# A change to a kernel

A Trainium2 kernel in Tile for eight cores. Each change is traced through the code before it is run; then its result is given, and at the end why.

## The inputs

From the reference program:

~~~python
kernel_name = 'mk_xattn_seq_d1_seqx_r4_fa4a87'
_drawn_inputs = setup_float32
def setup_float32(seed: int=0):
    np.random.seed(seed)
    _w = jnp.asarray
    def _rec_inputs():
        import jax
        import jax.numpy as jnp
        _rk = jax.random.key(0)
        x = -0.000125 + 0.9999 * jax.random.normal(jax.random.fold_in(_rk, 1), (16, 128, 1024), jnp.float32)
        _lenS = 128 - jax.random.randint(jax.random.fold_in(_rk, 7), (16,), 0, max(1, 128 // 4) + 1, jnp.int32)
        _lenS2 = 128 - jax.random.randint(jax.random.fold_in(_rk, 8), (16,), 0, max(1, 128 // 4) + 1, jnp.int32)
        _ctx_4096P = jax.random.normal(jax.random.fold_in(_rk, 11), (16, 16, 1024), jnp.float32)
        _ctx_4096c = jax.random.dirichlet(jax.random.fold_in(_rk, 511), 0.3 * jnp.ones((16,), jnp.float32), (16, 128))
        _ctx_4096t = jnp.einsum('bsk,bkd->bsd', _ctx_4096c, _ctx_4096P)
        _ctx_4096t = _ctx_4096t * jax.lax.rsqrt(jnp.mean(jnp.square(_ctx_4096t)) + 1e-12) * 0.953939
        ctx_4096 = -1.52775e-05 + 0.999936 * (_ctx_4096t + 0.3 * jax.random.normal(jax.random.fold_in(_rk, 611), (16, 128, 1024), jnp.float32))
        return (x, ctx_4096)
    x, ctx_4096 = _rec_inputs()
    def _L0_xattn_setup():
        import jax, jax.numpy as jnp
        import numpy as np
        B, C, N, H = (16, 128, 1024, 8)
        key = jax.random.key(0)
        ks = jax.random.split(key, 10)
        s = 0.02
        return {'rgb_emb': jax.random.normal(ks[0], (B, C, N), jnp.float32), 'geo_emb': jax.random.normal(ks[1], (B, C, N), jnp.float32), 'wq_rgb': jax.random.normal(ks[2], (C, C), jnp.float32) * s, 'wk_rgb': jax.random.normal(ks[3], (C, C), jnp.float32) * s, 'wv_rgb': jax.random.normal(ks[4], (C, C), jnp.float32) * s, 'wq_point': jax.random.normal(ks[5], (C, C), jnp.float32) * s, 'wk_point': jax.random.normal(ks[6], (C, C), jnp.float32) * s, 'wv_point': jax.random.normal(ks[7], (C, C), jnp.float32) * s, 'proj_r2p': jax.random.normal(ks[8], (C, C), jnp.float32) * s, 'proj_p2r': jax.random.normal(ks[9], (C, C), jnp.float32) * s}
    _L0_xattn_all = _L0_xattn_setup()
    _L0_xattn_in = {k: v for k, v in _L0_xattn_all.items() if k in ('wq_rgb', 'wk_rgb', 'wv_rgb', 'wq_point', 'wk_point', 'wv_point', 'proj_r2p', 'proj_p2r')}
    del _L0_xattn_all
    return {'x': x, 'ctx_4096': ctx_4096, 'L0_xattn_wq_rgb': _L0_xattn_in['wq_rgb'], 'L0_xattn_wk_rgb': _L0_xattn_in['wk_rgb'], 'L0_xattn_wv_rgb': _L0_xattn_in['wv_rgb'], 'L0_xattn_wq_point': _L0_xattn_in['wq_point'], 'L0_xattn_wk_point': _L0_xattn_in['wk_point'], 'L0_xattn_wv_point': _L0_xattn_in['wv_point'], 'L0_xattn_proj_r2p': _L0_xattn_in['proj_r2p'], 'L0_xattn_proj_p2r': _L0_xattn_in['proj_p2r']}
def setup_float32(seed=0):
    import zlib
    import numpy as np
    out = dict(_drawn_inputs(seed))
    spreads = {}
    factors = {'L0_xattn_wq_rgb': 8.0,
     'L0_xattn_wk_rgb': 8.0,
     'L0_xattn_wv_rgb': 5.733,
     'L0_xattn_wq_point': 8.0,
     'L0_xattn_wk_point': 8.0,
     'L0_xattn_wv_point': 6.041,
     'L0_xattn_proj_r2p': 5.559,
     'L0_xattn_proj_p2r': 5.836}
    for name, (base, spread) in spreads.items():
        noise = np.random.default_rng([zlib.crc32(name.encode()), seed]).standard_normal(out[name].shape)
        drawn = base * np.exp(spread * noise) if base else spread * noise
        out[name] = jnp.asarray(drawn.astype(out[name].dtype))
    for name, factor in factors.items():
        out[name] = (out[name] * factor).astype(out[name].dtype)
    return out
def setup_inputs():
    return {k: jnp.asarray(v).astype(jnp.bfloat16) for k, v in setup_float32(0).items()}
~~~

## The kernel

This version passes the check below.

~~~python
import itertools
import concourse.bass as bass
import concourse.tile as tile
from concourse import mybir
from concourse.libnrt import PhysicalAddress, TRN2_NUM_CORES_PER_NODE
from concourse.replica_groups import get_dma_mask_from_physical, logical_to_physical_core_id
BF = mybir.dt.bfloat16
F32 = mybir.dt.float32
ACTF = mybir.ActivationFunctionType
ALU = mybir.AluOpType
AX = mybir.AxisListType
ENG = mybir.EngineType
C, N, D = 128, 1024, 16
NB = 2
HALF = 512
BIG = -(2.0 ** 100)
def input_shard_spec():
    return {
        "x": (("core_a", "core_b", "hbm"), None, None),
        "ctx_4096": (("core_a", "core_b", "hbm"), None, None),
    }
def kernel(tc, ins, outs):
    nc = tc.nc
    x, g, out = ins["x"], ins["ctx_4096"], outs[0]
    W = {k[len("L0_xattn_"):]: v for k, v in ins.items() if k.startswith("L0_xattn_")}
    sl = [slice(0, HALF), slice(HALF, N)]
    quads = [slice(32 * q, 32 * q + 32) for q in range(4)]
    with (
        tc.sbuf_pool(name="const", bufs=1) as cp,
        tc.sbuf_pool(name="data", bufs=1) as dp,
        tc.psum_pool(name="bank", bufs=1) as pp,
    ):
        recv = [[dp.tile([C, N], BF, name=f"recv{r}_{b}") for b in range(NB)] for r in range(1, 8)]
        flat_recv = [t for row in recv for t in row]
        xs = [dp.tile([C, N], BF, name=f"x{b}") for b in range(NB)]
        gs = [dp.tile([C, N], BF, name=f"g{b}") for b in range(NB)]
        ot = [[dp.tile([C, HALF], BF, name=f"o{b}_{h}") for h in range(2)] for b in range(NB)]
        wt = {k: cp.tile([C, C], BF, name=f"n_{k}") for k in
              ("wq_rgb", "wk_rgb", "wk_point", "wq_point", "proj_p2r", "proj_r2p", "wv_point", "wv_rgb")}
        ident = cp.tile([C, C], BF, name="ident")
        mask = cp.tile([C, 2 * D], BF, name="mask")
        mfull = cp.tile([C, C], BF, name="mfull")
        junk = cp.tile([C, HALF], BF, name="junk")
        QK = [cp.tile([C, C], BF, name=f"QK{i}") for i in range(2)]
        KQ = cp.tile([C, 2, C], BF, name="KQ")
        PT = cp.tile([C, 2, C], BF, name="PT")
        sums = ((0, 0), (0, 1), (1, 0))
        xg = {bh: cp.tile([C, HALF], BF, name=f"xg{bh[0]}{bh[1]}") for bh in sums}
        VT = cp.tile([C, 2, C], BF, name="VT")
        groups = [
            [(1, 0, 0)], [(2, 0, 0)], [(1, 0, 1)], [(4, 0, 0)], [(5, 0, 0), (6, 0, 0)], [(3, 0, 0), (4, 0, 1)],
            [(5, 0, 1), (7, 0, 0), (2, 0, 1)], [(3, 0, 1)], [(6, 0, 1)], [(7, 0, 1)],
            [(1, 1, 0)], [(2, 1, 0), (4, 1, 0), (1, 1, 1)], [(5, 1, 0), (6, 1, 0), (3, 1, 0)],
            [(4, 1, 1), (5, 1, 1), (7, 1, 0)], [(2, 1, 1), (3, 1, 1)], [(6, 1, 1)], [(7, 1, 1)],
        ]
        sem_of = {p: i for i, gr in enumerate(groups) for p in gr}
        uid = itertools.count()
        def bank(i, shape, dt=F32):
            return pp.tile(shape, dt, name=f"bank{next(uid)}", offset=i * 2048)
        def dcopy(dst, src):
            nc.vector.tensor_copy(dst, src)
        def acopy(dst, src):
            nc.scalar.copy(dst, src)
        class Batch:
            def __init__(self, b):
                self.b = b
                t = lambda shape, nm, dt=BF: dp.tile(shape, dt, name=f"{nm}_{b}")
                self.xT = [t([C, 4, C], f"xT{h}") for h in range(2)]
                self.gT = ([t([C, 4, C], f"gT{h}") for h in range(2)] if b else
                           [t([C, 4, 4, 32], f"gT{h}") for h in range(2)])
                self.M = t([C, C], "M")
                self.T = [t([C, C], f"T{i}") for i in range(2)]
                self.nm = [t([C, 1], f"nm{i}", F32) for i in range(2)]
                self.ssum = [t([C, 1], f"ss{i}", F32) for i in range(2)]
                self.rs = [t([C, 1], f"rs{i}", F32) for i in range(2)]
                self.A = [t([C, 2 * D], f"A{i}") for i in range(2)]
                self.At = [t([C, 2 * D], f"At{i}") for i in range(2)]
                self.B = [t([C, C], f"B{i}") for i in range(2)]
                self.V = [[t([C, HALF], f"V{i}{h}") for h in range(2)] for i in range(2)]
                self.po, self.po_bank, self.pc, self.addend = {}, {}, {}, {}
            def tr(self, which, lo, n, bk):
                src = (xs, gs)[which][self.b]
                p = bank(bk, [C, n, C], BF)
                for k in range(n):
                    nc.tensor.transpose(p[:, k, :], src[:, (lo + k) * C:(lo + k + 1) * C], ident[:])
                return p
            def tr_rows(self, which, lo, rows, bks, pre=0):
                src = (xs, gs)[which][self.b]
                nt = C // rows // len(bks)
                ps = [bank(bk, [C, nt, 2 * HALF], BF) for bk in bks]
                for k in range(-pre, 4):
                    for r in range(C // rows):
                        rs = slice(rows * r, rows * r + rows)
                        d, t = ((512, junk[rs, 0:C]) if k < 0 else
                                (k * rows, src[rs, (lo + k) * C:(lo + k + 1) * C]))
                        nc.tensor.transpose(ps[r // nt][:, r % nt, d:d + rows], t, ident[rs, rs])
                return [p[:, :, 0:4 * rows].rearrange("p r (k q) -> p k r q", q=rows) for p in ps]
            def mm_M(self, pms, lo, n):
                for p, cs in zip(pms, (slice(0, 80), slice(80, C))):
                    for k in range(lo, lo + n):
                        nc.tensor.matmul(p[:], lhsT=self.xT[k // 4][:, k % 4, :], rhs=self.gT[k // 4][:, k % 4, cs],
                                         start=(k == 0), stop=(k == 7))
            def mm_M2(self, pms, lo, n):
                for p, qs in zip(pms, (slice(0, 3), slice(3, 4))):
                    for k in range(lo, lo + n):
                        nc.tensor.matmul(p[:], lhsT=self.xT[k // 4][:, k % 4, :], rhs=self.gT[k // 4][:, qs, k % 4, :],
                                         start=(k == 0), stop=(k == 7))
            def mm_T(self, i, bk):
                p = bank(bk, [C, C])
                nc.tensor.matmul(p[:], lhsT=self.M[:], rhs=QK[i][:], start=True, stop=True)
                return p
            def mm_mask(self, bk):
                p = bank(bk, [C, 2 * D])
                nc.tensor.matmul(p[:], lhsT=ident[:], rhs=mask[:], start=True, stop=False)
                return p
            def mm_S(self, i, p, masked=True):
                for q in quads:
                    if not masked:
                        nc.tensor.matmul(p[q, :], lhsT=ident[:, q], rhs=mask[:], start=True, stop=False)
                    l, r = (self.T[0][:, q], KQ[:, 0, q]) if i == 0 else (KQ[:, 1, q], self.T[1][:, q])
                    nc.tensor.matmul(p[q, :], lhsT=l, rhs=r, start=False, stop=True)
            def rmax(self, i, p):
                nc.vector.tensor_reduce(out=self.nm[i][:], in_=p[:], axis=AX.X, op=ALU.max, negate=True)
            def exp(self, i, p):
                nc.scalar.activation(out=self.A[i][:], in_=p[:], func=ACTF.Exp, bias=self.nm[i][:],
                                     accum_out=self.ssum[i][:])
            def tA(self, i):
                nc.vector.transpose(self.At[i][:], self.A[i][:])
            def recip(self, i):
                nc.vector.reciprocal(self.rs[i][:], self.ssum[i][:])
            def mm_B(self, i, bk):
                p = bank(bk, [C, C])
                for q in quads:
                    nc.tensor.matmul(p[q, :], lhsT=self.At[i][q, :], rhs=PT[q, i, :], start=True, stop=True)
                return p
            def evB(self, i, p):
                if i == 0:
                    nc.vector.tensor_scalar_mul(self.B[0][:], p[:], self.rs[0][:])
                else:
                    nc.scalar.activation(out=self.B[1][:], in_=p[:], func=ACTF.Copy, scale=self.rs[1][:])
            def mm_V(self, i, h, bk, part=None, into=None):
                r_ = (part if isinstance(part, slice) else
                      slice(0, HALF) if part is None else slice(part * 256, part * 256 + 256))
                s_ = slice(h * HALF + r_.start, h * HALF + r_.stop)
                p = bank(bk, [C, s_.stop - s_.start]) if into is None else into
                dst = p[:] if into is None else p[:, r_]
                nc.tensor.matmul(dst, lhsT=VT[:, i, :], rhs=(gs, xs)[i][self.b][:, s_], start=True, stop=True)
                return p
            def evV(self, eng, i, h, p, part=None):
                s_ = (part if isinstance(part, slice) else
                      slice(0, HALF) if part is None else slice(part * 256, part * 256 + 256))
                eng(self.V[i][h][:, s_], p[:, s_] if p.shape[-1] == HALF else p[:])
            def piece(self, name, h, c0, c1, bk):
                self.pc[name] = (h, slice(c0, c1))
                self.po_bank[name] = bk
            def resid(self, name, bare_x=False):
                h, cs = self.pc[name]
                w = cs.stop - cs.start
                full = slice(h * HALF + cs.start, h * HALF + cs.stop)
                self.po[name] = bank(self.po_bank[name], [C, w])
                if (self.b, h) in sums:
                    srcs = (xg[self.b, h][:, cs],)
                elif bare_x:
                    srcs, self.addend[name] = (gs[self.b][:, full],), xs[self.b][:, full]
                else:
                    srcs = (xs[self.b][:, full], gs[self.b][:, full])
                for i, src in enumerate(srcs):
                    nc.tensor.matmul(self.po[name][:], lhsT=ident[:], rhs=src, start=(i == 0), stop=False)
            def mm_out(self, names, order=(0, 1)):
                for i in order:
                    for name in names:
                        h, cs = self.pc[name]
                        first = name not in self.po
                        if first:
                            self.po[name] = bank(self.po_bank[name], [C, cs.stop - cs.start])
                            self.addend[name] = xg[self.b, h][:, cs]
                        nc.tensor.matmul(self.po[name][:], lhsT=self.B[i][:], rhs=self.V[i][h][:, cs],
                                         start=first, stop=(i == order[1]))
            def ev_out(self, eng, name):
                h, cs = self.pc[name]
                if name in self.addend:
                    nc.vector.tensor_tensor(out=ot[self.b][h][:, cs], in0=self.po[name][:], in1=self.addend[name],
                                            op=ALU.add)
                else:
                    eng(ot[self.b][h][:, cs], self.po[name][:])
        def wtr(names, bk):
            p = bank(bk, [C, len(names), C], BF)
            for i, k in enumerate(names):
                nc.tensor.transpose(p[:, i, :], wt[k][:], ident[:])
            return p
        def fill(n, cols=256):
            for _ in range(n):
                nc.tensor.matmul(pj[:, 0:cols], lhsT=junk[:, 0:C], rhs=junk[:, 0:cols], start=True, stop=True)
        with tc.manual_schedule(engines={ENG.PE, ENG.DVE, ENG.Activation, ENG.SP, ENG.Pool}):
            nc.sync.dma_start(out=xs[0][:, sl[0]], in_=x[0, :, sl[0]])
            nc.sync.dma_start(out=gs[0][:, sl[0]], in_=g[0, :, sl[0]])
            nc.sync.dma_start(out=xs[0][:, sl[1]], in_=x[0, :, sl[1]])
            nc.sync.dma_start(out=gs[0][:, sl[1]], in_=g[0, :, sl[1]])
            for k in ("wq_rgb", "wk_rgb", "wk_point", "wq_point", "proj_p2r"):
                nc.sync.dma_start(out=wt[k][:], in_=W[k][:, :])
            nc.sync.dma_start(out=xs[1][:], in_=x[1, :, :])
            nc.sync.dma_start(out=gs[1][:], in_=g[1, :, :])
            nc.scalar.preload_act_table(ACTF.Exp)
            nc.vector.memset(junk[:], 0.0)
            nc.vector.memset(ident[:], 0.0)
            nc.vector.memset(mfull[:], 0.0)
            nc.gpsimd.affine_select(out=ident[:], in_=ident[:], compare_op=ALU.not_equal, fill=1.0, base=0,
                                    pattern=[[-1, C]], channel_multiplier=1)
            m4 = mfull[:].rearrange("p (a b) -> p a b", b=D)
            nc.gpsimd.affine_select(out=m4, in_=m4, compare_op=ALU.is_ge, fill=BIG, base=0,
                                    pattern=[[-D, 8], [0, D]], channel_multiplier=1)
            nc.gpsimd.affine_select(out=m4, in_=m4, compare_op=ALU.is_ge, fill=BIG, base=D - 1,
                                    pattern=[[D, 8], [0, D]], channel_multiplier=-1)
            for k in ("wv_rgb", "wv_point", "proj_r2p"):
                nc.gpsimd.dma_start(out=wt[k][:], in_=W[k][:, :])
            def add_residuals(b, h):
                nc.gpsimd.tensor_tensor(out=xg[b, h][:], in0=xs[b][:, sl[h]], in1=gs[b][:, sl[h]], op=ALU.add)
            add_residuals(0, 0)
            add_residuals(0, 1)
            with tc.collective(replica_groups=[list(range(8))], shared_outs=[t[:] for t in flat_recv], sems=len(groups)) as cc:
                add_residuals(1, 0)
                pj = bank(6, [C, HALF])
                fill(3, 512)
                fill(1, 384)
                for q in quads:
                    nc.vector.tensor_copy(mask[q, :], mfull[q, q])
                a = Batch(0)
                for p in ((0, 0, 0, 114, 0), (1, 0, 114, 396, 3), (5, 0, 396, 512, 1), (2, 1, 0, 288, 7), (3, 1, 288, 416, 4), (4, 1, 416, 512, 6)):
                    a.piece(*p)
                def rows_of(t, n):
                    return t.rearrange("p k (r q) -> p k r q", r=n)
                (p,) = a.tr_rows(0, 0, 64, (0,))
                dcopy(rows_of(a.xT[0][:], 2), p)
                p, p_ = a.tr_rows(1, 0, 64, (2, 3), 3)
                dcopy(a.gT[0][:, 0:2], p[:, :, 0].rearrange("p k (n q) -> p n k q", q=32))
                acopy(a.gT[0][:, 2:4], p_[:, :, 0].rearrange("p k (n q) -> p n k q", q=32))
                (p,) = a.tr_rows(0, 4, 64, (4,), 3)
                dcopy(rows_of(a.xT[1][:], 2), p)
                p, p_ = a.tr_rows(1, 4, 32, (0, 6), 3)
                acopy(a.gT[1][:, 0:2], p.rearrange("p k r q -> p r k q"))
                dcopy(a.gT[1][:, 2:4], p_.rearrange("p k r q -> p r k q"))
                pms = [bank(2, [C, 96]), bank(4, [C, 32])]
                pqk0 = wtr(("wq_rgb",), 3)
                dcopy(QK[0][:], pqk0[:, 0, :])
                a.mm_M2(pms, 0, 4)
                a.mm_M2(pms, 4, 4)
                dcopy(a.M[:, 0:96], pms[0][:])
                acopy(a.M[:, 96:C], pms[1][:])
                pqk1 = wtr(("wk_rgb",), 0)
                dcopy(QK[1][:], pqk1[:, 0, :])
                pv1 = wtr(("wv_rgb",), 5)
                acopy(VT[:, 1, :], pv1[:, 0, :])
                pv0 = wtr(("wv_point",), 1)
                dcopy(VT[:, 0, :], pv0[:, 0, :])
                pkq = wtr(("wk_point", "wq_point"), 6)
                nc.vector.tensor_scalar_mul(KQ[:, 0], pkq[:, 0, :], 0.25)
                s0 = a.mm_mask(7)
                ppt = bank(3, [C, 2, C], BF)
                nc.tensor.transpose(ppt[:, 1, :], wt["proj_r2p"][:], ident[:])
                t0 = [bank(2, [C, 80]), bank(4, [C, 48])]
                for p, cs in zip(t0, (slice(0, 80), slice(80, C))):
                    nc.tensor.matmul(p[:], lhsT=a.M[:], rhs=QK[0][:, cs], start=True, stop=True)
                nc.tensor.transpose(ppt[:, 0, :], wt["proj_p2r"][:], ident[:])
                t1 = a.mm_T(1, 0)
                va, vb = slice(0, 368), slice(368, HALF)
                v10a = a.mm_V(1, 0, 5, va)
                acopy(a.T[0][:, 0:80], t0[0][:])
                dcopy(a.T[0][:, 80:C], t0[1][:])
                acopy(a.T[1][:], t1[:])
                nc.vector.tensor_scalar_mul(KQ[:, 1], pkq[:, 1, :], 0.25)
                dcopy(PT[:], ppt[:])
                a.mm_S(0, s0)
                s1 = bank(2, [C, 2 * D])
                a.mm_S(1, s1, False)
                a.evV(acopy, 1, 0, v10a, va)
                a.rmax(0, s0)
                a.rmax(1, s1)
                v10b = a.mm_V(1, 0, 4, vb)
                a.evV(dcopy, 1, 0, v10b, vb)
                v00 = a.mm_V(0, 0, 1)
                v11 = a.mm_V(1, 1, 6)
                v01 = bank(5, [C, HALF])
                a.mm_V(0, 1, 5, 0, v01)
                a.exp(0, s0)
                a.exp(1, s1)
                a.tA(0)
                a.recip(0)
                a.tA(1)
                a.recip(1)
                b0 = a.mm_B(0, 7)
                b1 = a.mm_B(1, 2)
                a.mm_V(0, 1, 5, 1, v01)
                a.resid(1)
                a.resid(3)
                a.evV(acopy, 0, 0, v00)
                a.evB(0, b0)
                a.evB(1, b1)
                for j in (slice(0, 288), slice(288, HALF)):
                    a.evV(dcopy, 1, 1, v11, j)
                    a.evV(acopy, 0, 1, v01, j)
                a.mm_out((0, 1, 5))
                a.mm_out((2,), (1, 0))
                a.mm_out((3,), (1, 0))
                a.resid(4)
                a.mm_out((4,), (1, 0))
                c = Batch(1)
                for p in ((0, 0, 0, 124, 0), (1, 0, 124, 388, 1), (5, 0, 388, 512, 6), (2, 1, 0, 256, 4), (3, 1, 256, 512, 5)):
                    c.piece(*p)
                px0 = [c.tr(0, 2 * j, 2, (2, 5)[j]) for j in range(2)]
                pg0 = [c.tr(1, 2 * j, 2, (0, 1)[j]) for j in range(2)]
                px1 = [c.tr(0, 4 + 2 * j, 2, (3, 7)[j]) for j in range(2)]
                pg1 = [c.tr(1, 4 + lo, n, bk) for lo, n, bk in ((0, 2, 6), (2, 1, 2), (3, 1, 0))]
                a.ev_out(dcopy, 0)
                a.ev_out(acopy, 1)
                a.ev_out(dcopy, 5)
                a.ev_out(dcopy, 2)
                a.ev_out(acopy, 3)
                a.ev_out(acopy, 4)
                dcopy(c.xT[0][:, 0:2, :], px0[0][:])
                acopy(c.xT[0][:, 2:4, :], px0[1][:])
                dcopy(c.gT[0][:, 0:2, :], pg0[0][:])
                acopy(c.gT[0][:, 2:4, :], pg0[1][:])
                dcopy(c.xT[1][:, 0:2, :], px1[0][:])
                acopy(c.xT[1][:, 2:4, :], px1[1][:])
                dcopy(c.gT[1][:, 0:2, :], pg1[0][:])
                dcopy(c.gT[1][:, 2:3, :], pg1[1][:])
                acopy(c.gT[1][:, 3:4, :], pg1[2][:])
                v10 = bank(4, [C, HALF])
                c.mm_V(1, 0, 4, 0, v10)
                c.evV(acopy, 1, 0, v10, 0)
                pms = [bank(5, [C, 80]), bank(1, [C, 48])]
                for lo in (0, 4, 6, 7):
                    c.mm_M(pms, lo, {0: 4, 4: 2}.get(lo, 1))
                acopy(c.M[:, 0:80], pms[0][:])
                dcopy(c.M[:, 80:C], pms[1][:])
                c.mm_V(1, 0, 4, 1, v10)
                c.evV(acopy, 1, 0, v10, 1)
                v00 = c.mm_V(0, 0, 6)
                c.evV(dcopy, 0, 0, v00)
                s0 = c.mm_mask(3)
                s1 = c.mm_mask(7)
                t0 = c.mm_T(0, 0)
                t1 = c.mm_T(1, 1)
                v11 = c.mm_V(1, 1, 5)
                acopy(c.T[0][:], t0[:])
                acopy(c.T[1][:], t1[:])
                c.mm_S(0, s0)
                c.mm_S(1, s1)
                v01a = c.mm_V(0, 1, 2, 0)
                c.evV(acopy, 1, 1, v11, 0)
                c.rmax(0, s0)
                c.rmax(1, s1)
                c.resid(2, True)
                v01b = c.mm_V(0, 1, 6, 1)
                c.resid(1)
                c.exp(0, s0)
                c.exp(1, s1)
                c.tA(0)
                c.recip(0)
                c.tA(1)
                c.recip(1)
                c.evV(acopy, 1, 1, v11, 1)
                c.evV(acopy, 0, 1, v01b, 1)
                b0 = c.mm_B(0, 3)
                b1 = c.mm_B(1, 7)
                c.resid(3)
                c.evB(0, b0)
                c.evV(dcopy, 0, 1, v01a, 0)
                c.evB(1, b1)
                c.mm_out((0, 1, 5))
                c.mm_out((2, 3))
                c.ev_out(dcopy, 0)
                c.ev_out(acopy, 1)
                c.ev_out(dcopy, 5)
                c.ev_out(dcopy, 2)
                c.ev_out(acopy, 3)
                for arm in tc.SwitchCoreId([ENG.Pool, ENG.SP], n=TRN2_NUM_CORES_PER_NODE):
                    cc.wait_entry_barrier(synchronizes=[])
                    rank = arm.logical % 8
                    base = arm.logical - rank
                    tgt = PhysicalAddress.from_phys(logical_to_physical_core_id(base, arm.node_id_4, trn_type="TRN2"))
                    if rank == 0:
                        waited = set()
                        def wait(r, b, h):
                            i = sem_of[(r, b, h)]
                            if i in waited:
                                return
                            waited.add(i)
                            n = 0
                            for r_, b_, h_ in groups[i]:
                                src = logical_to_physical_core_id(base + r_, arm.node_id_4, trn_type="TRN2")
                                n += get_dma_mask_from_physical(src, tgt.phys).bit_count()
                            cc.wait_inc(cc.sems[i], n,
                                        acquire=[recv[r_ - 1][b_][:, sl[h_]] for r_, b_, h_ in groups[i]])
                        def store(eng, r, b, h):
                            if r:
                                wait(r, b, h)
                            src = recv[r - 1][b][:, sl[h]] if r else ot[b][h][:]
                            eng.dma_start(out=out[r * NB + b, :, sl[h]], in_=src)
                        sp, pl = nc.sync, nc.gpsimd
                        for eng, r, b, h in (
                            (sp, 0, 0, 0), (sp, 0, 0, 1), (sp, 1, 0, 0), (sp, 2, 0, 0), (pl, 1, 0, 1), (sp, 4, 0, 0),
                            (pl, 5, 0, 0), (pl, 6, 0, 0), (sp, 3, 0, 0), (pl, 4, 0, 1), (sp, 5, 0, 1), (pl, 7, 0, 0),
                            (sp, 2, 0, 1), (sp, 3, 0, 1), (sp, 6, 0, 1), (sp, 0, 1, 0),
                            (pl, 7, 0, 1), (sp, 0, 1, 1), (sp, 1, 1, 0), (sp, 2, 1, 0), (pl, 4, 1, 0), (sp, 1, 1, 1),
                            (sp, 5, 1, 0), (pl, 6, 1, 0), (sp, 3, 1, 0), (pl, 4, 1, 1), (sp, 5, 1, 1), (pl, 7, 1, 0),
                            (pl, 2, 1, 1), (sp, 3, 1, 1), (sp, 6, 1, 1), (sp, 7, 1, 1),
                        ):
                            store(eng, r, b, h)
                    else:
                        mask_e = get_dma_mask_from_physical(arm.pa.phys, tgt.phys)
                        for b in range(NB):
                            for h in range(2):
                                cc.remote_dma(recv[rank - 1][b][:, sl[h]], ot[b][h][:],
                                              remote_sem=cc.sems[sem_of[(rank, b, h)]],
                                              pid=tgt.pnc, routing_id=tgt.rid, dma_engine_mask=mask_e)
            nc.sync.keepalive_nop([nc.sync.lower_ap(t[:]) for t in flat_recv])
            nc.sync.clobber_nop([nc.sync.lower_ap(t[:]) for row in ot for t in row])
~~~

## The check

Each version is built for the chip and then run in the instruction-level simulator with its race detector on. The run must end, and the outputs must be finite and agree with the reference within bounds. A version can fail by a data race, a semaphore race, a deadlock, NaN or inf, wrong values, a read of memory that it has not written, or a refusal by the build. The simulator fills memory that was never written with NaN and refuses most reads of bytes that still belong to an earlier tile. Tile gives a tile its slot at its first write; tiles of one tag take their slots in the order in which the code first writes them, while other ready work may be reordered; a deadlock over slots is found when the kernel is built. The race detector takes semaphore waits and drains, with what follows from them, as order. Queue order serves between TensorE's matmuls and transposes, except in the row-tile case below; on another engine it does not order a compute instruction's write after an earlier compute instruction's read, whatever the distance. It also counts as data races, when nothing orders them, two engines on one PSUM bank and 32-partition quadrant, reads included; two matmuls from different row tiles of one tiling mode into one bank and quadrant; and two Pool instructions in which different Q7 cores both read or both write the same 16 partitions, the cores being counted from each operand's start partition. A wait on an engine's compute instruction covers its earlier compute instructions. Most reads of SBUF or PSUM bytes last written under another tensor's name are refused, padding included.

## Change 1, to the kernel above

~~~diff
--- before.py
+++ after.py
@@ -293,9 +293,10 @@
                 a.resid(1)
                 a.resid(3)
                 a.evV(acopy, 0, 0, v00)
+                a.evV(dcopy, 1, 1, v11, slice(0, 36))
                 a.evB(0, b0)
                 a.evB(1, b1)
-                for j in (slice(0, 288), slice(288, HALF)):
+                for j in (slice(36, 288), slice(288, HALF)):
                     a.evV(dcopy, 1, 1, v11, j)
                     a.evV(acopy, 0, 1, v01, j)
                 a.mm_out((0, 1, 5))
~~~

### Trace

1. The diff has two hunks' worth of edits in one place, both in batch 0's evacuation of V.
 - Added before `a.evB(0, b0)`: `a.evV(dcopy, 1, 1, v11, slice(0, 36))`. It touches PSUM bank 6 (`v11`) and SBUF `V11_0`, columns 0:36, on the Vector engine.
 - The loop tuple goes from `(slice(0, 288), slice(288, HALF))` to `(slice(36, 288), slice(288, HALF))`. The loop drives two calls, `a.evV(dcopy, 1, 1, v11, j)` and `a.evV(acopy, 0, 1, v01, j)`, so it touches banks 6 and 5 and tiles `V11_0` and `V01_0`.

2. The added call. `evV` takes `s_ = part` for a slice and does `eng(self.V[i][h][:, s_], p[:, s_] if p.shape[-1] == HALF else p[:])`. `v11 = a.mm_V(1, 1, 6)` has `part=None`, so the bank tile is [128, 512] F32 and `p.shape[-1]` is 512. The copy is `V[1][1][:, 0:36]` from `p[:, 0:36]`, 128 by 36 on both sides. Vector may read PSUM, and the bf16 output is in SBUF, so the 4-byte write rule for PSUM does not apply.

3. Is bank 6 contended at this earlier point? Its earlier tile there, `pkq`, was read by the two Vector multiplies into `KQ`, before `mm_V(1, 1, 6)` wrote the bank. The next user is piece 4 through `a.resid(4)`, written later than the loop, a new tile on bank 6 that depends on the old tile's release. Between them only Vector reads bank 6. The Trainium skill's PSUM page counts conflicts by bank and quadrant; the neighbouring `evV(acopy, 0, 0, v00)` reads bank 1, `evB(0, b0)` bank 7 and `evB(1, b1)` bank 2. No second engine meets bank 6 here.

4. Loop by hand, first call, `V[1][1]`. Trip one copies 36:288 and trip two 288:512. With the added 0:36 the union is 0:512, with no gap or overlap. This destination is complete before `mm_out`.

5. Loop by hand, second call, `V[0][1]`, the one that shares `j`. Trip one: `acopy(V[0][1][:, 36:288], v01[:, 36:288])`. Trip two: `acopy(V[0][1][:, 288:512], v01[:, 288:512])`. The union is 36:512. Who writes columns 0:36 of `V01_0`? Searching batch 0's `evV` calls: (1,0) with `va` and `vb`, (0,0) whole, (1,1) three times, (0,1) the two in the loop. None covers `V[0][1][:, 0:36]`. In the earlier version the first trip started at 0 and covered it.

6. Could another writer fill those bytes? `self.V = [[t([C, HALF], f"V{i}{h}") ...` gives each batch its own named tile, `V01_0` and `V01_1`. The later `c.evV(..., 0, 1, ...)` calls write `V01_1`. No memset touches `V01_0`; the memsets name `junk`, `ident` and `mfull`. So the 36 columns, 72 bytes per partition, are never written under this name.

7. Are they read? `a.mm_out((2,), (1, 0))`: piece 2 is `(2, 1, 0, 288, 7)`, so h = 1 and cs = 0:288. For i = 1 the rhs is `V[1][1][:, 0:288]`, complete by step 4. For i = 0 the rhs is `V[0][1][:, 0:288]`, whose 0:36 was not written. Pieces 3 (288:416) and 4 (416:512) read only written columns. Pieces 0, 1 and 5 have h = 0 and use `V[0][0]`, complete.

8. What does that read give? The bytes are filled with NaN and the matmul with `lhsT=self.B[0][:]` is the first instruction to consume them. If the read itself were let through, NaN would land in bank 7 columns 0:36 and then `ot[0][1]` through `ev_out(dcopy, 2)`. The read comes before any such output.

9. Ordering of the remaining edits: each copy of `v11` follows the same matmul, and the three destinations are disjoint, so no new race or slot cycle appears. Semaphore counts and the collective arms are untouched.

10. Weighing: the added copy is sound, but the shared loop variable drops columns 0:36 of `V01_0`. The read by piece 2's second matmul is met on every schedule and every core. The forecast is a read of never-written memory, with NaN as the consequence behind it.

Verdict before the run: it reads memory that it has not written, or goes out of bounds (chance of passing: 2 in 100).

### Result

The version read memory that it had not written, or went out of bounds.

~~~text
concourse.bass_interp.WorkerFailure: Worker process crashed during simulation: 1 (exit code 1), 2 (exit code 1), 3 (exit code 1), 4 (exit code 1), 5 (exit code 1), 6 (exit code 1), 7 (exit code 1), 8 (exit code 1)
Worker 1 raised RuntimeError: Attempt to read data for sbuf tensor V01_0_209 (id: 68) accessed memory that's partially uninitialized
(The other workers' errors are in this exception's `raised`, and on stderr.)
~~~

## Trying a fix

Steps 5 to 7 of the trace found this: `V01_0_209` in the message is batch 0's `V[0][1]`, whose columns 0:36 lost their only writer when the shared `j` began at 36. The repair must return those columns to the `acopy` call alone and keep the early copy of `v11`.

~~~diff
--- before.py
+++ after.py
@@ -297,7 +297,7 @@
                 a.evB(0, b0)
                 a.evB(1, b1)
-                for j in (slice(36, 288), slice(288, HALF)):
+                for j, j0 in ((slice(36, 288), slice(0, 288)), (slice(288, HALF), slice(288, HALF))):
                     a.evV(dcopy, 1, 1, v11, j)
-                    a.evV(acopy, 0, 1, v01, j)
+                    a.evV(acopy, 0, 1, v01, j0)
                 a.mm_out((0, 1, 5))
                 a.mm_out((2,), (1, 0))
~~~

`V[0][1]` is again written over 0:288 and 288:512, while `V[1][1]` gets 0:36, 36:288 and 288:512, so piece 2 reads only written columns. The instruction count grows by the one early Vector copy. It reads bank 6 after its matmul, as the later Vector copies do, and piece 4 reuses that bank only after their release. No new tile or semaphore appears, so a hidden second fault is the small remaining risk. Chance of passing: 96 in 100.

The patched version passed the check.

The run confirms that the patched version passes the check; it was not run on a chip. The patch cures the fault: the `acopy` again writes `V[0][1]` over 0:288 and 288:512, with no order added beyond what those copies need. It gives up no part of the change, since the early copy of 0:36 and the narrowed later copy of `v11` both stay. The printed code shows no other loop over `evV` slices to mend.

## Why change 1 failed

The rule is the stated check: a matmul's read of memory that was never written fails. Before the change, the first trip's `slice(0, 288)` served both destinations and so covered all that piece 2 reads. The message gives no instruction, but in the printed code only piece 2's matmul with i = 0 reads columns 0:36 of `V[0][1]`.

A chip would be harmed too (not run): by the code, the matmul would multiply whatever bytes SBUF held there into output columns 512:548 of batch 0.

The trace in hindsight. The forecast was right, and by the real cause. Step 5 decided it, by running the second call that shares `j` and looking for another writer of the missing columns; step 7 found the reader. The patched version passed once those columns were written again, which bears this out. Step 10 has the read met "on every schedule and every core"; the code supports this, as the compute stands before the `SwitchCoreId` arms. The message lists workers 1 to 8 as crashed but prints only worker 1's error, so that the other seven failed on the same read rests on the code. The result settles step 8's doubt: the read itself is refused, before NaN reaches an output.

To carry over. When a change narrows a loop's slice because one copy in the body was partly hoisted, check every other call in the body that uses the same slice, and confirm that every part of each destination that is read is still written before that read.
